# A change to a kernel

A Trainium2 kernel in raw Bass. Each change is traced through the code before it is run; then its result is given, and at the end why.

## The inputs

From the reference program:

~~~python
kernel_name = 'mk_adj_preln_d1_adj_512_8aa2f9'
_drawn_inputs = setup_inputs
def setup_inputs(seed: int = 0):
    np.random.seed(seed)
    _w = jnp.asarray
    def _rec_inputs():
        import jax
        import jax.numpy as jnp
        _gk = jax.random.key(seed)
        x = -0.0002928 + 1 * jax.random.normal(jax.random.fold_in(_gk, 1), (64, 256, 512), jnp.float32)
        _a = jax.random.bernoulli(jax.random.fold_in(_gk, 2), 0.015625, (64, 256, 256))
        _a = jnp.logical_or(_a, jnp.swapaxes(_a, -1, -2))
        _a = jnp.logical_or(_a, jnp.eye(256, dtype=bool))
        adj = _a
        return x, adj
    x, adj = _rec_inputs()
    def _L0_gnn_setup():
        import jax, jax.numpy as jnp
        import numpy as np
        HEAD_NUM = 8
        THRESHOLD = 0.1
        NEG = -10000000000.0
        COS_EPS = 1e-08
        B, S, D = (8, 1024, 512)
        D_OUT = 512
        key = jax.random.key(seed)
        ks = jax.random.split(key, 12)
        embs = jax.random.normal(ks[0], (B, S, D), dtype=jnp.float32)
        lengths = jax.random.randint(ks[1], (B,), S // 2, S + 1)
        pad = jnp.arange(S)[None, :] >= lengths[:, None]
        score_mask = pad[:, :, None] | pad[:, None, :]
        sc = 1.0 / np.sqrt(D)
        mk = lambda k, shp: jax.random.normal(k, shp, dtype=jnp.float32) * sc
        return {'embs': embs, 'score_mask': score_mask, 'map_w': mk(ks[2], (D, D)), 'map_b': jnp.zeros((D,), jnp.float32), 'q_w': mk(ks[3], (D, D)), 'q_b': jnp.zeros((D,), jnp.float32), 'k_w': mk(ks[4], (D, D)), 'k_b': jnp.zeros((D,), jnp.float32), 'gcn_map_w': mk(ks[5], (D_OUT, D)), 'gcn_map_b': jnp.zeros((D_OUT,), jnp.float32), 'gcn_W': jax.random.normal(ks[6], (D_OUT // HEAD_NUM, D_OUT // HEAD_NUM), dtype=jnp.float32) * (1.0 / np.sqrt(D_OUT // HEAD_NUM))}
    _L0_gnn_all = _L0_gnn_setup()
    _L0_gnn_in = {k: v for k, v in _L0_gnn_all.items() if k in ('map_w', 'map_b', 'q_w', 'q_b', 'k_w', 'k_b', 'gcn_map_w', 'gcn_map_b', 'gcn_W', )}
    del _L0_gnn_all
    return {
        "x": x,
        "adj": adj,
        "L0_gnn_map_w": _L0_gnn_in["map_w"],
        "L0_gnn_map_b": _L0_gnn_in["map_b"],
        "L0_gnn_q_w": _L0_gnn_in["q_w"],
        "L0_gnn_q_b": _L0_gnn_in["q_b"],
        "L0_gnn_k_w": _L0_gnn_in["k_w"],
        "L0_gnn_k_b": _L0_gnn_in["k_b"],
        "L0_gnn_gcn_map_w": _L0_gnn_in["gcn_map_w"],
        "L0_gnn_gcn_map_b": _L0_gnn_in["gcn_map_b"],
        "L0_gnn_gcn_W": _L0_gnn_in["gcn_W"],
    }
def setup_inputs(seed=0):
    import zlib
    import numpy as np
    out = dict(_drawn_inputs(seed))
    spreads = {'L0_gnn_map_b': (0.0, 0.8),
     'L0_gnn_q_b': (0.0, 0.8),
     'L0_gnn_k_b': (0.0, 0.8),
     'L0_gnn_gcn_map_b': (0.0, 0.1)}
    factors = {'L0_gnn_map_w': 6.816, 'L0_gnn_q_w': 8.0, 'L0_gnn_k_w': 8.0}
    for name, (base, spread) in spreads.items():
        noise = np.random.default_rng([zlib.crc32(name.encode()), seed]).standard_normal(out[name].shape)
        drawn = base * np.exp(spread * noise) if base else spread * noise
        out[name] = jnp.asarray(drawn.astype(out[name].dtype))
    for name, factor in factors.items():
        out[name] = (out[name] * factor).astype(out[name].dtype)
    return out
~~~

## The kernel

This version passes the check below. Parts that the changes do not touch are left out, as marked.

~~~python
from contextlib import ExitStack
import concourse.bass as bass
from concourse import mybir
ALU = mybir.AluOpType
ACT = mybir.ActivationFunctionType
F32 = mybir.dt.float32
F16 = mybir.dt.float16
I32 = mybir.dt.int32
U8 = mybir.dt.uint8
P = 128
HEADS = 8
BIG = 3.0e38
NEG = -1.0e10
THRESHOLD = 0.1
LN_EPS = 1e-5
COS_EPS = 1e-8
U_H = 2.0**6
U_W = 2.0**6
U_M = 2.0**6
U_QK = 2.0**4
U_V = 2.0**6
U_N = 2.0**8
U_A = 2.0**15
SCORE = 1.0 / (8.0 * U_QK * U_QK)
RSQRT_MAGIC = float(0x5F3759DF - 0x400000)
class Batch:
    def __init__(self, j, c):
        self.j, self.c, self.parity = j, c, c % 2
    def count(self, per, k=0):
        return self.j * (2 * per) + (self.c * per + k)
    def of_parity(self, k):
        return self.j * 16 + (self.c // 2 + k) * 16
    def __add__(self, d):
        return Batch(self.j, self.c + d)
def wait(engine, semaphore, value):
    if isinstance(value, int) and value <= 0:
        return
    engine.wait_ge(semaphore, value)
def gnn_layer(nc, x, adj, wm_t, bm, wq_t, bq, wk_t, bk, wg, bg, gw_t, out):
    NB, S, D = x.shape
    T = S // P
    KC = D // P
    DK = D // HEADS
    VW = DK + 1
    G = 2
    CG = KC // G
    assert T == 2 and KC == 4 and DK == 64 and NB % 2 == 0 and NB >= 8
    x_v = x.rearrange("b (t p) d -> b p t d", p=P)
    out_v = out.rearrange("b (t p) d -> b p t d", p=P)
    adj_v = adj.rearrange("b (t p) s -> b p t s", p=P)
    with ExitStack() as ctx:
        def sb(name, shape, dt):
            return ctx.enter_context(nc.sbuf_tensor(name, shape, dt))
        def sem(name):
            return ctx.enter_context(nc.semaphore(name))
        ident = sb("ident", [P, P], F32)
        head_of = sb("head_of", [P, KC, HEADS], F32)
        w_hi = {n: sb(f"w{n}_hi", [P, KC, D], F16) for n in "mqkv"}
        w_lo = {n: sb(f"w{n}_lo", [P, KC, D], F16) for n in "mqkv"}
        bias = {n: sb(f"bias_{n}", [P, KC], F32) for n in "mqk"}
        bias_raw = {n: sb(f"bias_raw_{n}", [P, KC], F32) for n in "mqk"}
        bias_v = sb("bias_v", [P, D], F32)
        bg_raw = sb("bg_raw", [DK, HEADS], F32)
        gw_sb = sb("gw_sb", [DK, DK], F32)
        stage = [sb(f"stage{i}", [P, KC, D], F32) for i in range(2)]
        wg_sb = sb("wg_sb", [DK, HEADS, D], F32)
        c_three_halves = sb("c_three_halves", [P, 1], F32)
        c_unit_h = sb("c_unit_h", [P, 1], F32)
        c_unit_n = sb("c_unit_n", [P, 1], F32)
        x_in = [sb(f"x_in{i}", [P, T, D], F32) for i in range(2)]
        x_res = [sb(f"x_res{i}", [P, T, D], F32) for i in range(2)]
        adj_in = [sb(f"adj_in{i}", [P, T, S], U8) for i in range(2)]
        stats = sb("stats", [P, T, 6], F32)
        mean_var = sb("mean_var", [P, T, 2], F32)
        neg_mean = sb("neg_mean", [P, T], F32)
        half_var = sb("half_var", [P, T], F32)
        ln_y = sb("ln_y", [P, T], F32)
        ln_t = sb("ln_t", [P, T], F32)
        rstd = sb("rstd", [P, T], F32)
        shift = sb("shift", [P, T], F32)
        h32 = sb("h32", [P, T, D], F32)
        ht_hi = sb("ht_hi", [P, KC, S], F16)
        ht_lo = sb("ht_lo", [P, KC, S], F16)
        m32 = sb("m32", [P, KC, S], F32)
        m_hi = sb("m_hi", [P, KC, S], F16)
        m_lo = sb("m_lo", [P, KC, S], F16)
        m_sq = sb("m_sq", [P, KC, S], F32)
        half_ss = sb("half_ss", [P, T, HEADS], F32)
        rn_y = sb("rn_y", [P, T, HEADS], F32)
        rn_t = sb("rn_t", [P, T, HEADS], F32)
        rnorm = sb("rnorm", [P, T, HEADS], F32)
        rnorm_wide = sb("rnorm_wide", [P, T, HEADS, DK], F32)
        qk32 = {n: sb(f"{n}32", [P, KC, S], F32) for n in "qkn"}
        halves = {n: sb(f"{n}_halves", [P, KC, 2, S], F16) for n in "qkn"}
        left = {n: sb(f"{n}_left", [P, KC, 2, S], F16) for n in "qn"}
        right = {n: sb(f"{n}_right", [P, KC, 2, 2, S], F16) for n in "kn"}
        v32 = sb("v32", [P, T, D], F32)
        v_hi = [sb(f"v_hi{i}", [P, T, HEADS, VW], F16) for i in range(2)]
        v_lo = [sb(f"v_lo{i}", [P, T, HEADS, VW], F16) for i in range(2)]
        fill = [sb(f"fill{i}", [P, T, S], F32) for i in range(2)]
        keep = [sb(f"keep{i}", [P, T], F32) for i in range(2)]
        scores = [sb(f"scores{i}", [P, T, S], F32) for i in range(2)]
        neg_max = [sb(f"neg_max{i}", [P, T], F32) for i in range(2)]
        expo = [sb(f"expo{i}", [P, T, S], F32) for i in range(2)]
        attn = [sb(f"attn{i}", [P, T, S], F32) for i in range(2)]
        at_hi = [sb(f"at_hi{i}", [P, T, S], F16) for i in range(2)]
        at_lo = [sb(f"at_lo{i}", [P, T, S], F16) for i in range(2)]
        z_sum = [sb(f"z_sum{i}", [P, T, HEADS], F32) for i in range(2)]
        o_sb = [sb(f"o_sb{i}", [P, T, HEADS, VW], F32) for i in range(2)]
        den = sb("den", [P, T, HEADS], F32)
        z_unit = sb("z_unit", [P, T, HEADS], F32)
        rden = sb("rden", [P, T, HEADS], F32)
        r_row = sb("r_row", [P, T, HEADS], F32)
        y = [sb(f"y{i}", [P, T, D], F32) for i in range(2)]
        ps_proj = [ctx.enter_context(nc.psum_tensor(f"ps_proj{i}", [P, D], F32)) for i in range(2)]
        ps_s = [ctx.enter_context(nc.psum_tensor(f"ps_s{i}", [P, T, S], F32)) for i in range(2)]
        ps_c = [ctx.enter_context(nc.psum_tensor(f"ps_c{i}", [P, T, S], F32)) for i in range(2)]
        ps_at = ctx.enter_context(nc.psum_tensor("ps_at", [P, T, S], F32))
        ps_o = ctx.enter_context(nc.psum_tensor("ps_o", [P, D], F32))
        ps_o_head = ps_o[:, 0:T * VW].rearrange("p (t w) -> p t w", t=T)
        ps_ss = ps_o[:, 256:256 + T * HEADS].rearrange("p (t h) -> p t h", t=T)
        wts_loaded = {n: sem(f"wts_loaded_{n}") for n in ("m", "q", "k", "g", "b")}
        consts_steps = sem("consts_steps")
        stage_split = sem("stage_split")
        wv_made = sem("wv_made")
        w_hi_made = sem("w_hi_made")
        w_lo_made = sem("w_lo_made")
        bias_made = sem("bias_made")
        v_cols_set = sem("v_cols_set")
        x_loaded = [sem(f"x_loaded{i}") for i in range(2)]
        adj_loaded = [sem(f"adj_loaded{i}") for i in range(2)]
        x_kept = [sem(f"x_kept{i}") for i in range(2)]
        y_stored = [sem(f"y_stored{i}") for i in range(2)]
        stats_made = sem("stats_made")
        meanvar_made = sem("meanvar_made")
        ln_prep = sem("ln_prep")
        ln_step = sem("ln_step")
        h_made = sem("h_made")
        ht_ready = sem("ht_ready")
        ht_hi_made = sem("ht_hi_made")
        ht_lo_made = sem("ht_lo_made")
        m_ready = sem("m_ready")
        m32_made = sem("m32_made")
        m_hi_made = sem("m_hi_made")
        m_lo_made = sem("m_lo_made")
        m_sq_made = sem("m_sq_made")
        ss_ready = sem("ss_ready")
        ss_prep = sem("ss_prep")
        rn_step = sem("rn_step")
        rn_wide_made = sem("rn_wide_made")
        rn_ready = sem("rn_ready")
        n32_made = sem("n32_made")
        n_hi_made = sem("n_hi_made")
        n_lo_made = sem("n_lo_made")
        v_ready = sem("v_ready")
        v32_made = sem("v32_made")
        v_hi_made = sem("v_hi_made")
        v_lo_made = sem("v_lo_made")
        qk_ready = {n: sem(f"{n}_ready") for n in "qk"}
        qk32_made = {n: sem(f"{n}32_made") for n in "qk"}
        qk_hi_made = {n: sem(f"{n}_hi_made") for n in "qk"}
        qk_lo_made = {n: sem(f"{n}_lo_made") for n in "qk"}
        left_stacked = {n: [sem(f"{n}_left_stacked{g}") for g in range(G)] for n in "qn"}
        right_stacked = {n: [sem(f"{n}_right_stacked{g}") for g in range(G)] for n in "kn"}
        mask_made = sem("mask_made")
        s_ready = sem("s_ready")
        masked = sem("masked")
        exp_made = sem("exp_made")
        c_ready = sem("c_ready")
        attn_made = sem("attn_made")
        at_ready = sem("at_ready")
        at_hi_made = sem("at_hi_made")
        at_lo_made = sem("at_lo_made")
        o_ready = sem("o_ready")
        o_copied = sem("o_copied")
        fin_step = sem("fin_step")
        y_scaled = sem("y_scaled")
        y_made = sem("y_made")
        block = ctx.enter_context(nc.Block())
        def pipeline(engine, step, before, after):
            before()
            step(Batch(0, -1), attend=False, project=True, norm=True, finish=False)
            step(Batch(0, 0), attend=True, project=True, norm=True, finish=False)
            step(Batch(0, 1), attend=True, project=True, norm=True, finish=True)
            step(Batch(0, 2), attend=True, project=True, norm=True, finish=True)
            with engine.Fori(0, (NB - 6) // 2) as j:
                step(Batch(j, 3), attend=True, project=True, norm=True, finish=True)
                step(Batch(j, 4), attend=True, project=True, norm=True, finish=True)
            step(Batch(0, NB - 3), attend=True, project=True, norm=True, finish=True)
            step(Batch(0, NB - 2), attend=True, project=True, norm=False, finish=True)
            step(Batch(0, NB - 1), attend=True, project=False, norm=False, finish=True)
            after()
        @block.sync
        def _(sp):
            def load(b):
                sp.dma_start(x_in[b.parity][:, :, :], x_v[b.count(1)]).then_inc(x_loaded[b.parity], 16)
                sp.dma_start(adj_in[b.parity][:, :, :], adj_v[b.count(1)]).then_inc(adj_loaded[b.parity], 16)
            def keep_x(b):
                sp.dma_start(x_res[b.parity][:, :, :], x_in[b.parity][:, :, :]).then_inc(x_kept[b.parity], 16)
            def store(b):
                sp.dma_start(out_v[b.count(1)], y[b.parity][:, :, :]).then_inc(y_stored[b.parity], 16)
            def before():
                load(Batch(0, 0))
                for name, dst, src in (("m", stage[0], wm_t), ("q", stage[1], wq_t)):
                    sp.dma_start(dst[:, :, :], src.rearrange("(k p) f -> p k f", p=P)).then_inc(wts_loaded[name], 16)
                for n, src in (("m", bm), ("q", bq), ("k", bk)):
                    sp.dma_start(bias_raw[n][:, :], src).then_inc(wts_loaded["b"], 16)
                sp.dma_start(bg_raw[:, :], bg).then_inc(wts_loaded["b"], 16)
                sp.dma_start(gw_sb[:, :], gw_t).then_inc(wts_loaded["g"], 16)
                sp.dma_start(wg_sb[:, :, :], wg.rearrange("(h d) k -> d h k", d=DK)).then_inc(wts_loaded["g"], 16)
                sp.wait_ge(stage_split, 1)
                sp.dma_start(stage[0][:, :, :], wk_t.rearrange("(k p) f -> p k f", p=P)).then_inc(wts_loaded["k"], 16)
            def stack_left(name, g):
                chunks = slice(CG * g, CG * (g + 1))
                for e in range(2):
                    for half in range(2):
                        sp.dma_start(left[name][half * DK:(half + 1) * DK, chunks, e, :],
                                     halves[name][e * DK:(e + 1) * DK, chunks, half, :]).then_inc(left_stacked[name][g], 16)
            def stack_right(name, g):
                chunks = slice(CG * g, CG * (g + 1))
                for e in range(2):
                    for rows in (slice(0, DK), slice(DK, P)):
                        sp.dma_start(right[name][rows, chunks, e, :, :],
                                     halves[name][e * DK:(e + 1) * DK, chunks, :, :]).then_inc(right_stacked[name][g], 16)
            def step(b, attend, project, norm, finish):
                n, n2, o = b + 1, b + 2, b + (-1)
                if attend:
                    wait(sp, qk_lo_made["q"], b.count(2, 2))
                    stack_left("q", 1)
                if norm:
                    if attend:
                        wait(sp, mask_made, n.count(1, 1))
                    load(n2)
                if project:
                    wait(sp, qk_lo_made["k"], n.count(2, 1))
                    stack_right("k", 0)
                    wait(sp, qk_lo_made["q"], n.count(2, 1))
                    stack_left("q", 0)
                    wait(sp, n_lo_made, n.count(2, 1))
                    stack_left("n", 0)
                    stack_right("n", 0)
                if finish:
                    wait(sp, y_made, o.count(1, 1))
                    store(o)
                if project:
                    if not finish:
                        sp.wait_ge(x_loaded[n.parity], 16)
                    keep_x(n)
                    wait(sp, n_lo_made, n.count(2, 2))
                    stack_left("n", 1)
                    stack_right("n", 1)
                    wait(sp, qk_lo_made["k"], n.count(2, 2))
                    stack_right("k", 1)
            def after():
                last = Batch(0, NB - 1)
                wait(sp, y_made, last.count(1, 1))
                store(last)
                for parity in range(2):
                    sp.wait_ge(y_stored[parity], 16 * (NB // 2))
            pipeline(sp, step, before, after)
        @block.tensor
        def _(pe):
            def three_passes(dst, st_hi, st_lo, mv_hi, mv_lo, start, stop):
                nc.tensor.matmul(dst, st_hi, mv_hi, start=start, stop=False)
                nc.tensor.matmul(dst, st_hi, mv_lo, start=False, stop=False)
                return nc.tensor.matmul(dst, st_lo, mv_hi, start=False, stop=stop)
            def project_rows(n_w, src_hi, src_lo, bank, g, half):
                c = CG * g + half
                cols = slice(c * P, (c + 1) * P)
                for k in range(KC):
                    mm = three_passes(bank[:, half * S:(half + 1) * S], w_hi[n_w][:, k, cols], w_lo[n_w][:, k, cols],
                                      src_hi[:, k, :], src_lo[:, k, :], k == 0, k == KC - 1)
                return mm
            def piece_m(n, g, half):
                if half == 0 and g == 0:
                    wait(pe, ht_lo_made, n.count(2, 2))
                    wait(pe, qk32_made["q"], n.count(2, 0))
                mm = project_rows("m", ht_hi, ht_lo, ps_proj[g], g, half)
                if half == 1:
                    mm.then_inc(m_ready, 1)
            def piece_v(n, t, half):
                if half == 0 and t == 0:
                    wait(pe, m32_made, n.count(2, 1))
                if half == 0 and t == 1:
                    wait(pe, qk32_made["q"], n.count(2, 1))
                rows = slice(t * P, (t + 1) * P)
                for k in (2 * half, 2 * half + 1):
                    mm = three_passes(ps_proj[0][:, :], ht_hi[:, k, rows], ht_lo[:, k, rows],
                                      w_hi["v"][:, k, :], w_lo["v"][:, k, :], k == 0, k == KC - 1)
                if half == 1:
                    mm.then_inc(v_ready, 1)
            def piece_k(n, g, half):
                if half == 0 and g == 0:
                    wait(pe, m_lo_made, n.count(2, 2))
                if half == 0 and g == 1:
                    wait(pe, v32_made, n.count(2, 2))
                mm = project_rows("k", m_hi, m_lo, ps_proj[1 - g], g, half)
                if half == 1:
                    mm.then_inc(qk_ready["k"], 1)
            def piece_q(n, g, half):
                if half == 0 and g == 0:
                    wait(pe, v32_made, n.count(2, 1))
                if half == 0 and g == 1:
                    wait(pe, qk32_made["k"], n.count(2, 2))
                mm = project_rows("q", m_hi, m_lo, ps_proj[0], g, half)
                if half == 1:
                    mm.then_inc(qk_ready["q"], 1)
            PIECES = [(piece_m, 0), (piece_m, 1), (piece_v, 0), (piece_k, 0),
                      (piece_q, 0), (piece_v, 1), (piece_k, 1), (piece_q, 1)]
            def transpose_h(b, t):
                wait(pe, h_made, b.count(2, t + 1))
                if t == 0:
                    wait(pe, n32_made, b.count(2, 0))
                else:
                    wait(pe, ht_lo_made, b.count(2, 1))
                for k in range(KC):
                    mm = nc.tensor.transpose(ps_proj[1][:, k * P:(k + 1) * P], h32[:, t, k * P:(k + 1) * P], ident[:, :])
                mm.then_inc(ht_ready, 1)
            def sum_squares(n, attend):
                wait(pe, m_sq_made, n.count(2, 2))
                if attend:
                    wait(pe, o_copied, (n + (-1)).count(8, 3))
                for t in range(T):
                    for c in range(KC):
                        mm = nc.tensor.matmul(ps_ss[:, t, :], m_sq[:, c, t * P:(t + 1) * P], head_of[:, c, :],
                                              start=(c == 0), stop=(c == KC - 1))
                mm.then_inc(ss_ready, 1)
            def spread_norms(n, g):
                if g == 0:
                    wait(pe, rn_wide_made, n.count(1, 1))
                    wait(pe, qk32_made["k"], n.count(2, 1))
                else:
                    wait(pe, n32_made, n.count(2, 1))
                wide = rnorm_wide[:, :, :, :].rearrange("p t h d -> p t (h d)")
                for half in range(CG):
                    c = CG * g + half
                    for t in range(T):
                        mm = nc.tensor.transpose(ps_proj[1][:, half * S + t * P:half * S + (t + 1) * P],
                                                 wide[:, t, c * P:(c + 1) * P], ident[:, :])
                mm.then_inc(rn_ready, 1)
            def gram(dst, l, r, h):
                c, e = h // 2, h % 2
                for t in range(T):
                    for half in range(2):
                        mm = nc.tensor.matmul(dst[:, t, :], l[:, c, e, t * P:(t + 1) * P], r[:, c, e, half, :],
                                              start=(half == 0), stop=(half == 1))
                return mm
            def score(b, h):
                if h % 4 == 0:
                    wait(pe, left_stacked["q"][h // 4], b.count(64, 64))
                    wait(pe, right_stacked["k"][h // 4], b.count(64, 64))
                wait(pe, masked, b.count(8, h - 1))
                gram(ps_s[h % 2], left["q"], right["k"], h).then_inc(s_ready, 1)
            def cosine(b, h):
                if h % 4 == 0:
                    wait(pe, left_stacked["n"][h // 4], b.count(64, 64))
                    wait(pe, right_stacked["n"][h // 4], b.count(64, 64))
                wait(pe, attn_made, b.count(8, h - 1))
                gram(ps_c[h % 2], left["n"], right["n"], h).then_inc(c_ready, 1)
            def transpose_attn(b, h):
                wait(pe, attn_made, b.count(8, h + 1))
                wait(pe, at_lo_made, b.count(8, h))
                for t in range(T):
                    for u in range(T):
                        mm = nc.tensor.transpose(ps_at[:, u, t * P:(t + 1) * P], attn[h % 2][:, t, u * P:(u + 1) * P],
                                                 ident[:, :])
                mm.then_inc(at_ready, 1)
            def weigh_values(b, h, ss_in_bank):
                a = b.parity
                if h == 0:
                    wait(pe, v_lo_made, b.count(2, 2))
                wait(pe, at_lo_made, b.count(8, h + 1))
                wait(pe, o_copied, b.count(8, h))
                if ss_in_bank:
                    wait(pe, ss_prep, (b + 1).count(2, 1))
                for t in range(T):
                    rows = slice(t * P, (t + 1) * P)
                    for u in range(T):
                        mm = three_passes(ps_o_head[:, t, :], at_hi[h % 2][:, u, rows], at_lo[h % 2][:, u, rows],
                                          v_hi[a][:, u, h, :], v_lo[a][:, u, h, :], u == 0, u == T - 1)
                mm.then_inc(o_ready, 1)
            def before():
                pe.wait_ge(wts_loaded["g"], 32)
                folded = [ps_proj[0][:, :], ps_proj[1][:, :], ps_s[0][:, :, :].rearrange("p t s -> p (t s)"),
                          ps_s[1][:, :, :].rearrange("p t s -> p (t s)")]
                for k in range(KC):
                    for h in range(HEADS):
                        mm = nc.tensor.matmul(folded[k][:, h * DK:(h + 1) * DK], wg_sb[:, h, k * P:(k + 1) * P],
                                              gw_sb[:, :], start=True, stop=True)
                    mm.then_inc(wv_made, 1)
                pe.wait_ge(wts_loaded["b"], 64)
                for h in range(HEADS):
                    mm = nc.tensor.matmul(ps_o[:, h * DK:(h + 1) * DK], bg_raw[:, h:h + 1].to_broadcast([DK, P]),
                                          gw_sb[:, :], start=True, stop=True)
                mm.then_inc(wv_made, 1)
                pe.wait_ge(consts_steps, 4)
                pe.wait_ge(w_lo_made, 4)
                pe.wait_ge(bias_made, 5)
                for t in range(T):
                    transpose_h(Batch(0, 0), t)
            def step(b, attend, project, norm, finish):
                n, n2 = b + 1, b + 2
                for h in range(HEADS):
                    following = (b, h + 1) if h + 1 < HEADS else (n, 0)
                    fill_bank = attend if h + 1 < HEADS else project
                    if fill_bank:
                        score(*following)
                    if attend:
                        transpose_attn(b, h)
                    if project and h == 3:
                        sum_squares(n, attend)
                    if norm and h == 7:
                        transpose_h(n2, 0)
                    piece, g = PIECES[h]
                    if project:
                        piece(n, g, 0)
                    if fill_bank:
                        cosine(*following)
                    if norm and h == 7:
                        transpose_h(n2, 1)
                    if project:
                        piece(n, g, 1)
                    if project and h in (4, 5):
                        spread_norms(n, h - 4)
                    if attend:
                        weigh_values(b, h, project and h == 3)
            pipeline(pe, step, before, lambda: None)
        @block.scalar
        def _(act):
            UQ = U_QK / (U_M * U_W)
            def add_bias(n, name, scale, g, ready, dst, made):
                bank = ps_proj[{"m": g, "k": 1 - g, "q": 0}[name]]
                wait(act, ready, n.count(2, g + 1))
                for half in range(CG):
                    c = CG * g + half
                    ins = nc.scalar.activation(dst[:, c, :], bank[:, half * S:(half + 1) * S], ACT.Identity,
                                               bias=bias[name][:, c:c + 1], scale=scale)
                ins.then_inc(made, 1)
            def normalise(b, t):
                wait(act, ln_step, b.count(14, 14))
                if t == 0:
                    wait(act, ht_ready, b.count(2, 0))
                nc.scalar.activation(h32[:, t, :], x_in[b.parity][:, t, :], ACT.Relu, bias=shift[:, t:t + 1],
                                     scale=rstd[:, t:t + 1]).then_inc(h_made, 1)
            def split_ht(b, t):
                wait(act, ht_ready, b.count(2, t + 1))
                wait(act, v_ready, b.count(2, 0))
                nc.scalar.activation(ht_hi[:, :, t * P:(t + 1) * P], ps_proj[1][:, :].rearrange("p (k s) -> p k s", k=KC),
                                     ACT.Copy).then_inc(ht_hi_made, 1)
            def split_v(n, t):
                wait(act, v32_made, n.count(2, t + 1))
                wait(act, o_ready, n.count(8, -8))
                nc.scalar.activation(v_hi[n.parity][:, t, :, 0:DK], v32[:, t, :].rearrange("p (h d) -> p h d", d=DK),
                                     ACT.Copy).then_inc(v_hi_made, 1)
            def widen_norms(n):
                wait(act, rn_step, n.count(13, 13))
                nc.scalar.activation(rnorm_wide[:, :, :, :].rearrange("p t h d -> p (t h) d"),
                                     rnorm[:, :, :].rearrange("p t h -> p (t h)").unsqueeze(2).to_broadcast([P, T * HEADS, DK]),
                                     ACT.Copy).then_inc(rn_wide_made, 1)
            def exponentials(b, h):
                wait(act, masked, b.count(8, h + 1))
                wait(act, attn_made, b.count(8, h - 1))
                for t in range(T):
                    ins = nc.scalar.activation(expo[h % 2][:, t, :], scores[h % 2][:, t, :], ACT.Exp,
                                               bias=neg_max[h % 2][:, t:t + 1], scale=-1.0,
                                               accum_out=z_sum[b.parity][:, t, h:h + 1])
                ins.then_inc(exp_made, 1)
            def split_at(b, h):
                wait(act, at_ready, b.count(8, h + 1))
                wait(act, o_ready, b.count(8, h - 1))
                nc.scalar.activation(at_hi[h % 2][:, :, :], ps_at[:, :, :], ACT.Copy, scale=U_A).then_inc(at_hi_made, 1)
            def copy_o(b, h):
                wait(act, o_ready, b.count(8, h + 1))
                if h == 0:
                    wait(act, y_made, b.count(1, -1))
                nc.scalar.activation(o_sb[b.parity][:, :, h, :], ps_o_head, ACT.Relu).then_inc(o_copied, 1)
            def before():
                for i, name in enumerate("mqk"):
                    act.wait_ge(wts_loaded[name], 16)
                    nc.scalar.activation(w_hi[name][:, :, :], stage[i % 2][:, :, :], ACT.Copy,
                                         scale=U_W).then_inc(w_hi_made, 1)
                act.wait_ge(wv_made, 4)
                for k in range(KC):
                    src = ps_proj[k][:, :] if k < 2 else ps_s[k - 2][:, :, :].rearrange("p t s -> p (t s)")
                    nc.scalar.activation(w_hi["v"][:, k, :], src, ACT.Copy, scale=U_W).then_inc(w_hi_made, 1)
                for t in range(T):
                    normalise(Batch(0, 0), t)
                split_ht(Batch(0, 0), 0)
            def step(b, attend, project, norm, finish):
                n, n2 = b + 1, b + 2
                for h in range(HEADS):
                    following = (b, h + 1) if h + 1 < HEADS else (n, 0)
                    if h == 0 and project:
                        split_ht(n, 1)
                    if h == 0 and attend:
                        add_bias(b, "q", UQ, 1, qk_ready["q"], qk32["q"], qk32_made["q"])
                    if project and h in (1, 2):
                        if h == 1:
                            wait(act, n32_made, n.count(2, 0))
                        add_bias(n, "m", U_M / (U_H * U_W), h - 1, m_ready, m32, m32_made)
                    if project and h in (4, 7):
                        add_bias(n, "k", UQ, h // 7, qk_ready["k"], qk32["k"], qk32_made["k"])
                    if project and h == 5:
                        add_bias(n, "q", UQ, 0, qk_ready["q"], qk32["q"], qk32_made["q"])
                    if h == 0 and finish:
                        copy_o(b + (-1), HEADS - 1)
                    if h > 0 and attend:
                        copy_o(b, h - 1)
                    if attend:
                        split_at(b, h)
                    if norm and h == 7:
                        split_ht(n2, 0)
                    if attend if h + 1 < HEADS else project:
                        exponentials(*following)
                    if project and h in (3, 6):
                        split_v(n, h // 6)
                    if project and h == 4:
                        widen_norms(n)
                    if norm and h == 6:
                        for t in range(T):
                            normalise(n2, t)
            pipeline(act, step, before, lambda: copy_o(Batch(0, NB - 1), HEADS - 1))
        @block.vector
        def _(dve):
# ... lines 525 to 547 left out
            def split_ht(b, t):
                wait(dve, ht_hi_made, b.count(2, t + 1))
                nc.vector.tensor_tensor(ht_lo[:, :, t * P:(t + 1) * P], ps_proj[1][:, :].rearrange("p (k s) -> p k s", k=KC),
                                        ht_hi[:, :, t * P:(t + 1) * P], ALU.subtract).then_inc(ht_lo_made, 1)
            def half_of(src, g):
                return src[:, CG * g:CG * (g + 1), :]
            def split_m_hi(n, g):
                wait(dve, m32_made, n.count(2, g + 1))
                if g == 0:
                    wait(dve, qk_ready["k"], n.count(2, 0))
                nc.vector.tensor_copy(half_of(m_hi, g), half_of(m32, g)).then_inc(m_hi_made, 1)
            def split_qk(n, name, g):
                high, low = half_of(halves[name], g)[:, :, 0, :], half_of(halves[name], g)[:, :, 1, :]
                wait(dve, qk32_made[name], n.count(2, g + 1))
                nc.vector.tensor_copy(high, half_of(qk32[name], g)).then_inc(qk_hi_made[name], 1)
                wait(dve, qk_hi_made[name], n.count(2, g + 1))
                nc.vector.tensor_tensor(low, half_of(qk32[name], g), high, ALU.subtract).then_inc(qk_lo_made[name], 1)
            def v_bias(n, t):
                wait(dve, v_ready, n.count(2, t + 1))
                wait(dve, v_lo_made, n.count(2, 0))
                nc.vector.scalar_tensor_tensor(out=v32[:, t, :], in0=ps_proj[0][:, :], scalar=U_V / (U_H * U_W),
                                               in1=bias_v[:, :], op0=ALU.mult, op1=ALU.add).then_inc(v32_made, 1)
            def squares_out(n):
                wait(dve, ss_ready, n.count(1, 1))
                wait(dve, rn_step, n.count(13, 0))
                nc.vector.tensor_scalar(half_ss[:, :, :], ps_ss, 0.5, 0.5 * (COS_EPS * U_M)**2, ALU.mult,
                                        ALU.max).then_inc(ss_prep, 1)
                wait(dve, ss_prep, n.count(2, 1))
                nc.vector.tensor_scalar(rn_y[:, :, :].bitcast(I32), half_ss[:, :, :].bitcast(I32), -0.5, RSQRT_MAGIC,
                                        ALU.mult, ALU.add).then_inc(ss_prep, 1)
            def unit_vectors(n, g):
                wait(dve, rn_ready, n.count(2, g + 1))
                wait(dve, n_lo_made, n.count(2, g))
                nc.vector.tensor_tensor(half_of(qk32["n"], g), half_of(m32, g),
                                        ps_proj[1][:, :].rearrange("p (c s) -> p c s", c=CG), ALU.mult).then_inc(n32_made, 1)
                wait(dve, n32_made, n.count(2, g + 1))
                nc.vector.tensor_copy(half_of(halves["n"], g)[:, :, 0, :], half_of(qk32["n"], g)).then_inc(n_hi_made, 1)
            def mask_scores(b, h):
                if h == 0:
# ... lines 587 to 598 left out
            def threshold(b, h):
                wait(dve, exp_made, b.count(8, h + 1))
                wait(dve, c_ready, b.count(8, h + 1))
                wait(dve, at_ready, b.count(8, h - 1))
                nc.vector.scalar_tensor_tensor(out=attn[h % 2][:, :, :], in0=ps_c[h % 2][:, :, :],
                                               scalar=THRESHOLD * U_N * U_N, in1=expo[h % 2][:, :, :],
                                               op0=ALU.is_gt, op1=ALU.mult).then_inc(attn_made, 1)
            def split_at(b, h):
                wait(dve, at_hi_made, b.count(8, h + 1))
                nc.vector.scalar_tensor_tensor(out=at_lo[h % 2][:, :, :], in0=ps_at[:, :, :], scalar=U_A,
                                               in1=at_hi[h % 2][:, :, :], op0=ALU.mult, op1=ALU.subtract)\
                    .then_inc(at_lo_made, 1)
            def row_factors(b):
# ... lines 612 to 616 left out
                for t in range(T):
                    ins = nc.vector.scalar_tensor_tensor(out=den[:, t, :], in0=o_sb[a][:, t, :, DK], scalar=keep[a][:, t:t + 1],
                                                         in1=z_unit[:, t, :], op0=ALU.mult, op1=ALU.add)
                ins.then_inc(fin_step, 1)
# ... lines 621 to 626 left out
            def before():
# ... lines 628 to 643 left out
                for c in range(KC):
                    ins = nc.vector.memset(head_of[DK:P, c, 2 * c + 1:2 * c + 2], 1.0)
                ins.then_inc(bias_made, 1)
                dve.wait_ge(wts_loaded["b"], 64)
# ... lines 648 to 653 left out
            def step(b, attend, project, norm, finish):
                n, n2 = b + 1, b + 2
                for h in range(HEADS):
                    following = (b, h + 1) if h + 1 < HEADS else (n, 0)
                    fill_bank = attend if h + 1 < HEADS else project
                    if project and h == 0:
                        split_ht(n, 1)
                    if project and h in (3, 6):
                        v_bias(n, h // 6)
                    if project and h == 5:
                        unit_vectors(n, 0)
                    if fill_bank:
                        mask_scores(*following)
                    if attend:
                        split_at(b, h)
                    if attend and h == 0:
                        split_qk(b, "q", 1)
                    if project and h in (1, 2):
                        split_m_hi(n, h - 1)
                    if project and h == 3:
                        squares_out(n)
                    if project and h in (4, 7):
                        split_qk(n, "k", h // 7)
                    if project and h == 5:
                        split_qk(n, "q", 0)
                    if norm and h == 7:
                        split_ht(n2, 0)
                    if fill_bank:
                        threshold(*following)
                    if project and h == 6:
                        unit_vectors(n, 1)
                    if finish and h == 1:
                        row_factors(b + (-1))
                    if norm and h == 4:
                        layer_norm(n2)
            pipeline(dve, step, before, lambda: row_factors(Batch(0, NB - 1)))
        @block.gpsimd
        def _(pool):
# ... lines 692 to 694 left out
            def rsqrt(semaphore, b, per, yv, half, tmp, made, unit):
                shape = list(yv.shape)
                steps = 0
                def done(ins):
                    nonlocal steps
                    ins.then_inc(semaphore, 1)
                    steps += 1
                    wait(pool, semaphore, b.count(per, steps))
                def const(c):
                    return c[:, 0:1].to_broadcast([P, shape[1]]) if len(shape) == 2 else c[:, 0:1].to_broadcast([P, shape[1]])
                for _ in range(3):
                    done(nc.gpsimd.tensor_tensor(tmp, yv, yv, ALU.mult))
# ... lines 707 to 710 left out
            def keep_rows(n):
                a = n.parity
                nc.gpsimd.tensor_scalar(keep[a][:, :], adj_in[a][:, :, 0], -1.0, 1.0, ALU.mult, ALU.add)
            def masks(n):
                a = n.parity
                if isinstance(n.j, int):
                    wait(pool, adj_loaded[a], n.of_parity(1))
                else:
                    pool.wait_ge(adj_loaded[a], adj_count[a])
                    pool.reg_add(adj_count[a], adj_count[a], 16)
                nc.gpsimd.tensor_scalar(fill[a][:, :, :], adj_in[a][:, :, :], NEG / SCORE, None, ALU.mult).then_inc(mask_made, 1)
            def half_of(src, g):
                return src[:, CG * g:CG * (g + 1), :]
            def split_m(n, g):
                wait(pool, m_hi_made, n.count(2, g + 1))
                nc.gpsimd.tensor_tensor(half_of(m_sq, g), half_of(m32, g), half_of(m32, g), ALU.mult).then_inc(m_sq_made, 1)
                nc.gpsimd.tensor_tensor(half_of(m_lo, g), half_of(m32, g), half_of(m_hi, g), ALU.subtract).then_inc(m_lo_made, 1)
            def norms(n):
                flat = "p t h -> p (t h)"
                wait(pool, ss_prep, n.count(2, 2))
                wait(pool, rn_wide_made, n.count(1, 0))
                rsqrt(rn_step, n, 13, rn_y[:, :, :].rearrange(flat), half_ss[:, :, :].rearrange(flat),
                      rn_t[:, :, :].rearrange(flat), rnorm[:, :, :].rearrange(flat), c_unit_n)
            def split_v(n, t):
                wait(pool, v_hi_made, n.count(2, t + 1))
                nc.gpsimd.tensor_tensor(v_lo[n.parity][:, t, :, 0:DK], v32[:, t, :].rearrange("p (h d) -> p h d", d=DK),
                                        v_hi[n.parity][:, t, :, 0:DK], ALU.subtract).then_inc(v_lo_made, 1)
            def layer_norm(b):
                wait(pool, ln_prep, b.count(3, 3))
                wait(pool, h_made, b.count(2, 0))
                rsqrt(ln_step, b, 14, ln_y[:, :], half_var[:, :], ln_t[:, :], rstd[:, :], c_unit_h)
                wait(pool, ln_step, b.count(14, 13))
                nc.gpsimd.tensor_tensor(shift[:, :], neg_mean[:, :], rstd[:, :], ALU.mult).then_inc(ln_step, 1)
            def split_n(n, g):
                wait(pool, n_hi_made, n.count(2, g + 1))
                nc.gpsimd.tensor_tensor(half_of(halves["n"], g)[:, :, 1, :], half_of(qk32["n"], g),
                                        half_of(halves["n"], g)[:, :, 0, :], ALU.subtract).then_inc(n_lo_made, 1)
            def scale_rows(b):
                a = b.parity
                wait(pool, fin_step, b.count(5, 5))
                wait(pool, y_stored[a], b.of_parity(0))
                nc.gpsimd.tensor_tensor(y[a][:, :, :].rearrange("p t (h d) -> p (t h) d", d=DK),
                                        o_sb[a][:, :, :, 0:DK].rearrange("p t h d -> p (t h) d"),
                                        r_row[:, :, :].rearrange("p t h -> p (t h)").unsqueeze(2).to_broadcast([P, T * HEADS, DK]),
                                        ALU.mult).then_inc(y_scaled, 1)
            def add_residual(b):
                a = b.parity
                wait(pool, y_scaled, b.count(1, 1))
                wait(pool, x_kept[a], b.of_parity(1))
                nc.gpsimd.tensor_tensor(y[a][:, :, :], y[a][:, :, :], x_res[a][:, :, :], ALU.add).then_inc(y_made, 1)
            def before():
# ... lines 762 to 765 left out
                for i in range(2):
                    nc.gpsimd.memset(v_hi[i][:, :, :, DK:VW], 1.0)
                    ins = nc.gpsimd.memset(v_lo[i][:, :, :, DK:VW], 0.0)
                ins.then_inc(v_cols_set, 1)
                pool.wait_ge(consts_steps, 2)
                nc.gpsimd.affine_select(out=ident[:, :], in_=ident[:, :], compare_op=ALU.not_equal, fill=1.0, base=0,
                                        pattern=[[-1, P]], channel_multiplier=1).then_inc(consts_steps, 1)
                for c in range(KC):
                    ins = nc.gpsimd.memset(head_of[0:DK, c, 2 * c:2 * c + 1], 1.0)
                ins.then_inc(consts_steps, 1)
                pool.wait_ge(consts_steps, 4)
# ... lines 777 to 779 left out
            def step(b, attend, project, norm, finish):
                n, n2 = b + 1, b + 2
                for h in range(HEADS):
                    if project and h == 0:
                        if attend:
                            wait(pool, x_kept[b.parity], b.of_parity(1))
                        masks(n)
                    if project and h in (1, 2):
                        split_m(n, h - 1)
                    if project and h == 3:
                        norms(n)
                        split_v(n, 0)
                    if finish and h == 4:
                        scale_rows(b + (-1))
                    if project and h in (5, 7):
                        split_n(n, h // 7)
                    if project and h == 5:
                        keep_rows(n)
                    if norm and h == 5:
                        layer_norm(n2)
                    if project and h == 6:
                        split_v(n, 1)
                    if finish and h == 6:
                        add_residual(b + (-1))
            def after():
                scale_rows(Batch(0, NB - 1))
                add_residual(Batch(0, NB - 1))
            pipeline(pool, step, before, after)
def kernel(x, adj, L0_gnn_map_w, L0_gnn_map_b, L0_gnn_q_w, L0_gnn_q_b, L0_gnn_k_w, L0_gnn_k_b,
# ... lines 809 to 827 left out
    args = [nc.dram_tensor(name, a.shape, mybir.dt.from_np(a.dtype), kind="ExternalInput").ap()
            for name, a in arrays.items()]
    result = nc.dram_tensor("result", arrays["in_x"].shape, F32, kind="ExternalOutput").ap()
# ... lines 831 to 834 left out
~~~

## The check

Each version is built for the chip and then run in the instruction-level simulator with its race detector on. The run must end, and the outputs must be finite and agree with the reference within bounds. A version can fail by a data race, a semaphore race, a deadlock, NaN or inf, wrong values, a read of memory that it has not written, or a refusal by the build. The simulator fills memory that was never written with NaN and refuses most reads of bytes that still belong to an earlier tile.

## Change 1, to the kernel above

~~~diff
--- before.py
+++ after.py
@@ -160,8 +160,9 @@
         qk32_made = {n: sem(f"{n}32_made") for n in "qk"}
         qk_hi_made = {n: sem(f"{n}_hi_made") for n in "qk"}
         qk_lo_made = {n: sem(f"{n}_lo_made") for n in "qk"}
-        left_stacked = {n: [sem(f"{n}_left_stacked{g}") for g in range(G)] for n in "qn"}
-        right_stacked = {n: [sem(f"{n}_right_stacked{g}") for g in range(G)] for n in "kn"}
+        q_stacked = [[sem(f"q_stacked{g}{e}") for e in range(2)] for g in range(G)]
+        k_stacked = [[sem(f"k_stacked{g}{e}") for e in range(2)] for g in range(G)]
+        n_stacked = [[sem(f"n_stacked{g}{e}") for e in range(2)] for g in range(G)]
         mask_made = sem("mask_made")
         s_ready = sem("s_ready")
         masked = sem("masked")
@@ -210,35 +211,38 @@
                 sp.dma_start(wg_sb[:, :, :], wg.rearrange("(h d) k -> d h k", d=DK)).then_inc(wts_loaded["g"], 16)
                 sp.wait_ge(stage_split, 1)
                 sp.dma_start(stage[0][:, :, :], wk_t.rearrange("(k p) f -> p k f", p=P)).then_inc(wts_loaded["k"], 16)
-            def stack_left(name, g):
+            def stack_left(name, g, e, stacked):
                 chunks = slice(CG * g, CG * (g + 1))
-                for e in range(2):
-                    for half in range(2):
-                        sp.dma_start(left[name][half * DK:(half + 1) * DK, chunks, e, :],
-                                     halves[name][e * DK:(e + 1) * DK, chunks, half, :]).then_inc(left_stacked[name][g], 16)
-            def stack_right(name, g):
+                for half in range(2):
+                    sp.dma_start(left[name][half * DK:(half + 1) * DK, chunks, e, :],
+                                 halves[name][e * DK:(e + 1) * DK, chunks, half, :]).then_inc(stacked[g][e], 16)
+            def stack_right(name, g, e, stacked):
                 chunks = slice(CG * g, CG * (g + 1))
-                for e in range(2):
-                    for rows in (slice(0, DK), slice(DK, P)):
-                        sp.dma_start(right[name][rows, chunks, e, :, :],
-                                     halves[name][e * DK:(e + 1) * DK, chunks, :, :]).then_inc(right_stacked[name][g], 16)
+                for rows in (slice(0, DK), slice(DK, P)):
+                    sp.dma_start(right[name][rows, chunks, e, :, :],
+                                 halves[name][e * DK:(e + 1) * DK, chunks, :, :]).then_inc(stacked[g][e], 16)
             def step(b, attend, project, norm, finish):
                 n, n2, o = b + 1, b + 2, b + (-1)
                 if attend:
                     wait(sp, qk_lo_made["q"], b.count(2, 2))
-                    stack_left("q", 1)
+                    for e in range(2):
+                        stack_left("q", 1, e, q_stacked)
                 if norm:
                     if attend:
                         wait(sp, mask_made, n.count(1, 1))
                     load(n2)
                 if project:
                     wait(sp, qk_lo_made["k"], n.count(2, 1))
-                    stack_right("k", 0)
+                    for e in range(2):
+                        stack_right("k", 0, e, k_stacked)
                     wait(sp, qk_lo_made["q"], n.count(2, 1))
-                    stack_left("q", 0)
+                    stack_left("q", 0, 0, q_stacked)
                     wait(sp, n_lo_made, n.count(2, 1))
-                    stack_left("n", 0)
-                    stack_right("n", 0)
+                    for e in range(2):
+                        if e == 1:
+                            stack_left("q", 0, e, q_stacked)
+                        stack_left("n", 0, e, n_stacked)
+                        stack_right("n", 0, e, n_stacked)
                 if finish:
                     wait(sp, y_made, o.count(1, 1))
                     store(o)
@@ -247,10 +251,12 @@
                         sp.wait_ge(x_loaded[n.parity], 16)
                     keep_x(n)
                     wait(sp, n_lo_made, n.count(2, 2))
-                    stack_left("n", 1)
-                    stack_right("n", 1)
+                    for e in range(2):
+                        stack_left("n", 1, e, n_stacked)
+                        stack_right("n", 1, e, n_stacked)
                     wait(sp, qk_lo_made["k"], n.count(2, 2))
-                    stack_right("k", 1)
+                    for e in range(2):
+                        stack_right("k", 1, e, k_stacked)
             def after():
                 last = Batch(0, NB - 1)
                 wait(sp, y_made, last.count(1, 1))
@@ -346,15 +352,14 @@
                                               start=(half == 0), stop=(half == 1))
                 return mm
             def score(b, h):
-                if h % 4 == 0:
-                    wait(pe, left_stacked["q"][h // 4], b.count(64, 64))
-                    wait(pe, right_stacked["k"][h // 4], b.count(64, 64))
+                if h % 4 < 2:
+                    wait(pe, q_stacked[h // 4][h % 2], b.count(32, 32))
+                    wait(pe, k_stacked[h // 4][h % 2], b.count(32, 32))
                 wait(pe, masked, b.count(8, h - 1))
                 gram(ps_s[h % 2], left["q"], right["k"], h).then_inc(s_ready, 1)
             def cosine(b, h):
-                if h % 4 == 0:
-                    wait(pe, left_stacked["n"][h // 4], b.count(64, 64))
-                    wait(pe, right_stacked["n"][h // 4], b.count(64, 64))
+                if h % 4 < 2:
+                    wait(pe, n_stacked[h // 4][h % 2], b.count(64, 64))
                 wait(pe, attn_made, b.count(8, h - 1))
                 gram(ps_c[h % 2], left["n"], right["n"], h).then_inc(c_ready, 1)
             def transpose_attn(b, h):
~~~

### Trace

1. Hunks in the diff's order.
- Semaphores: `left_stacked` and `right_stacked` (8 in all) become `q_stacked`, `k_stacked` and `n_stacked`, each [g][e] (12 in all).
- `stack_left` and `stack_right` take `e` and a semaphore table. Each call issues two DMAs from `halves` into `left` or `right`, with 16 per DMA.
- The SP `step` loops over `e`. The `e == 1` part of `stack_left("q", 0, ...)` moves below `wait(sp, n_lo_made, n.count(2, 1))`, and the other stacks stay between the same waits.
- The PE `score` waits at `h % 4 < 2` on q and k with `count(32, 32)`. `cosine` waits once, on `n_stacked`, with `count(64, 64)`.

2. Names and indices. The printed code has no remaining use of `left_stacked` or `right_stacked`. `q_stacked[h // 4][h % 2]` is [0][0] for h=0, [0][1] for h=1, [1][0] for h=4 and [1][1] for h=5. The declared lists are 2 by 2, with g outermost, matching `stacked[g][e]`. Counting every printed `sem(...)` gives 79 in all, against the 256 on the core that the Trainium skill's overview states, of which some are reserved. No SBUF or PSUM tensor is added.

3. Totals per batch.
- q: one call per (g, e), two DMAs, 32.
- k: one call, two DMAs, 32.
- n: left plus right, four DMAs, 64.

`Batch(0,0).count(32,32)` is 32, `Batch(0,1)` gives 64 and `Batch(j,3)` gives 64j+128. With NB=64 the loop has 29 trips, so j=28 at c=4 is batch 60 and the wait is 64·28+160=1952=32·61. The last batch, 63, waits for 2048=32·64. For n the last wait is 4096=64·64. Each is the exact total through its own batch, on both loop and tail forms.

4. Does each gram have its bytes? `gram` uses `c, e = h // 2, h % 2`. The chunks of group g are 2g and 2g+1, so group 0 holds heads 0 to 3.
- Head 0 (c=0, e=0) waits on [0][0].
- Head 1 (c=0, e=1) waits on [0][1].
- Head 2 (c=1, e=0) is covered by head 0's wait, because each DMA moves both chunks.
- Head 3 (c=1, e=1) is covered by head 1's wait.
- Heads 4 to 7 repeat this with g=1.

Both partition halves of `left` are written (`half` 0 and 1), as are both row slices of `right`, so all 128 contraction rows exist. The PE takes heads in order, hence the earlier wait precedes heads 2 and 3.

5. Can a partial count satisfy a wait? The Trainium skill's DMA page warns that DMAs sharing a semaphore fill each other's counts, and an intermediate value does not say which bytes landed. Within one batch the waits ask for the sum of all DMAs on the semaphore, so none can be missing. The hazard would be the next batch's increments arriving before the earlier batch's wait. For `q_stacked[0][1]` of n, the wait is in `score(n, 1)` at step n, h=0. The next increments need `qk_lo_made["q"]` of n+1, which needs `qk32_made["q"]`, then `qk_ready["q"]` from `piece_q` at h=4 of the same PE step, after that wait. The chain orders them.

6. The same question for the other semaphores.
- `k_stacked[0][1]`: wait at h=0; `piece_k` g=0 of the next batch is at h=3.
- `k_stacked[1][1]`: `score(b, 5)` is issued at h=4; `piece_k` g=1 is at h=6.
- `q_stacked[1][1]`: wait also at h=4; `piece_q` g=1 is at h=7.
- `n_stacked[0][1]`: `cosine(b, 1)` is at h=0. The next increments follow `n_lo_made`, `n_hi_made` and `rn_ready` from `spread_norms(n, 0)` at h=4.
- `n_stacked[1][1]`: `cosine(b, 5)` is inside h=4; `spread_norms(n, 1)` comes at the end of h=5.

The e=0 waits come one head earlier. Every wait precedes the signal that lets its next increment be issued.

7. Are `halves` rewritten before the e=1 DMAs have read them? `split_qk` has no direct wait on the stacks, so the PE must carry it. For q group 0, DVE rewrites `halves["q"]` only after `qk32_made["q"]` of n+1, which follows `piece_q` at h=4, after `score(n, 1)` waited for both e=1 DMAs. For k group 0 the relation is h=0 before h=3; for k group 1, h=4 before h=6; for q group 1, h=4 before h=7. For n group 1, DVE's high-half copy comes after `rn_ready` at h=5, while `cosine(b, 5)` waited at h=4. Pool's low half follows the high half. The later wait of the odd head still sits ahead of every rewriter.

8. Can the stacks overwrite rows that the PE still reads? `left["q"]` group 0 is last read by `score(b, 3)`, issued at h=2, before `piece_q` at h=4; the Trainium skill's TensorE page says matmuls complete in program order, so `qk_ready` covers it. `right["k"]` group 0 is released from `piece_k` at h=3, again after h=2. `right["k"]` group 1 is last read by `score(b, 7)`, placed before the pieces of h=6, and `piece_k` g=1 increments at the end of h=6. `left["q"]` group 1 follows `piece_q` at h=7.

9. The tightest one is n group 1: `cosine(b, 7)` runs at h=6, but `rn_ready` g=1 already came at h=5. Could `stack_left("n", 1, ...)` pass it? On DVE, `threshold(b, 7)` at h=6 waits `c_ready` for `b.count(8, 8)` and precedes `unit_vectors(n, 1)` in the stream. `n32_made`, `n_hi_made` and `n_lo_made` come afterwards, and SP waits `n_lo_made` at `n.count(2, 2)`. Thus the cosine has finished before the DMA is issued.

10. Does moving q e=1 behind `n_lo_made` make a cycle? `n_lo_made(n, 1)` needs `unit_vectors(n, 0)`, DVE h=5, and PE up to `spread_norms` at h=4 of step b. In that stretch the PE needs only batch b stacks, up to group 1, issued in the previous SP step or at this step's head (`stack_left("q", 1, ...)`). The first user of n's q e=1 is `score(n, 1)` in the next step. In the prologue, b=-1, `score(0, 0)` at h=7 needs e=0 only; `cosine(0, 0)` needs n e=0. SP issues q e=1 before any later wait, so no wait stands on its own consequence. `qk_lo_made["q"]` was already awaited, so the moved DMA reads finished halves.

11. DMA operands keep their slices: 64 partitions, steps through dim 0 only, fp16 on both sides, so no cast on HWDGE. The final batch's stacks are all awaited by heads 0, 1, 4 and 5. The left-out parts of `mask_scores` and `before` do not show a use of the renamed semaphores; that cannot be checked.

12. No fault follows from the printed lines. The riskiest new access is the odd heads' read of `left["n"]` and `right["n"]` group 1 with the later wait. It is closed by `wait(pe, n_stacked[h // 4][h % 2], b.count(64, 64))` for the read, and by `threshold`'s `c_ready` wait for the next overwrite. The forecast is a pass.

Verdict before the run: it passes the check (chance of passing: 93 in 100).

### Result

The version passed the check.

## Why change 1 passed

A near version was refused by the build:

~~~text
AssertionError: Cannot rearrange SBTensorHandle or PSumTensorHandle across different partitions
  line 258, in _: pipeline(sp, step, before, after)
  line 182, in pipeline: step(Batch(0, -1), attend=False, project=True, norm=True, finish=False)
  line 234, in step: stack_right("k", 0)
  line 221, in stack_right: sp.dma_start(right[name][:, chunks, e, :, :].rearrange("(r p) c f s -> r p c f s", r=2),
~~~

From that version to this one (the hunks that bear on the fault; 3 others are left out):

~~~diff
--- before.py
+++ after.py
@@ -211,19 +212,20 @@
                 sp.wait_ge(stage_split, 1)
                 sp.dma_start(stage[0][:, :, :], wk_t.rearrange("(k p) f -> p k f", p=P)).then_inc(wts_loaded["k"], 16)
-            def stack_left(name, g):
+            def stack_left(name, g, e, stacked):
                 chunks = slice(CG * g, CG * (g + 1))
-                for e in range(2):
-                    sp.dma_start(left[name][:, chunks, e, :].rearrange("(f p) c s -> f p c s", f=2),
-                                 halves[name][e * DK:(e + 1) * DK, chunks, :, :].rearrange("p c f s -> f p c s")).then_inc(left_stacked[name][g], 16)
-            def stack_right(name, g):
+                for half in range(2):
+                    sp.dma_start(left[name][half * DK:(half + 1) * DK, chunks, e, :],
+                                 halves[name][e * DK:(e + 1) * DK, chunks, half, :]).then_inc(stacked[g][e], 16)
+            def stack_right(name, g, e, stacked):
                 chunks = slice(CG * g, CG * (g + 1))
-                for e in range(2):
-                    sp.dma_start(right[name][:, chunks, e, :, :].rearrange("(r p) c f s -> r p c f s", r=2),
-                                 halves[name][e * DK:(e + 1) * DK, chunks, :, :].unsqueeze(0).to_broadcast([2, DK, CG, 2, S])).then_inc(right_stacked[name][g], 16)
+                for rows in (slice(0, DK), slice(DK, P)):
+                    sp.dma_start(right[name][rows, chunks, e, :, :],
+                                 halves[name][e * DK:(e + 1) * DK, chunks, :, :]).then_inc(stacked[g][e], 16)
             def step(b, attend, project, norm, finish):
                 n, n2, o = b + 1, b + 2, b + (-1)
                 if attend:
                     wait(sp, qk_lo_made["q"], b.count(2, 2))
-                    stack_left("q", 1)
+                    for e in range(2):
+                        stack_left("q", 1, e, q_stacked)
                 if norm:
                     if attend:
@@ -345,13 +353,12 @@
                 return mm
             def score(b, h):
-                if h % 4 == 0:
-                    wait(pe, left_stacked["q"][h // 4], b.count(32, 32))
-                    wait(pe, right_stacked["k"][h // 4], b.count(32, 32))
+                if h % 4 < 2:
+                    wait(pe, q_stacked[h // 4][h % 2], b.count(32, 32))
+                    wait(pe, k_stacked[h // 4][h % 2], b.count(32, 32))
                 wait(pe, masked, b.count(8, h - 1))
                 gram(ps_s[h % 2], left["q"], right["k"], h).then_inc(s_ready, 1)
             def cosine(b, h):
-                if h % 4 == 0:
-                    wait(pe, left_stacked["n"][h // 4], b.count(32, 32))
-                    wait(pe, right_stacked["n"][h // 4], b.count(32, 32))
+                if h % 4 < 2:
+                    wait(pe, n_stacked[h // 4][h % 2], b.count(64, 64))
                 wait(pe, attn_made, b.count(8, h - 1))
                 gram(ps_c[h % 2], left["n"], right["n"], h).then_inc(c_ready, 1)
~~~

The near version was refused over an operand shape in `stack_right`; this change keeps the row slices of the kernel above, which already built. For each `e`, the near version built one DMA over all 128 rows and split them with `rearrange("(r p) c f s -> r p c f s", r=2)`. The build stopped there: "Cannot rearrange SBTensorHandle or PSumTensorHandle across different partitions". The traceback names `stack_right("k", 0)` in the first step, where `attend=False` skips the earlier `stack_left`. Its `left` form, `"(f p) c s -> f p c s"`, would likely meet the same assertion (not run).

The rule comes from the message. The Trainium skill's DMA page agrees on the hardware side: for an SBUF operand of a DMA, the partition is taken from dim 0 only. Here each DMA takes a plain 64-row slice, `for rows in (slice(0, DK), slice(DK, P))` and `left[name][half * DK:(half + 1) * DK, chunks, e, :]`.

Separate DMAs, with a semaphore for each `e`, need a recount. Per (g, e), q and k each get two DMAs, 32, and n gets four, 64. The waits `count(32, 32)` and `count(64, 64)` ask for exactly those totals, and `h % 4 < 2` makes head 1 or 5 wait before head 3 or 7 reads the same `e`. For `n` group 1, `threshold` waits `c_ready` before `unit_vectors(n, 1)`, which leads to the next overwrite.

The trace in hindsight. The forecast was right. Steps 3 to 10 decided it: the totals 32, 32 and 64, the order of each wait before the next increment, and `threshold` before `unit_vectors(n, 1)`. Step 11 named the 64-partition slices, which is what the near version's message turns on, though it gave it one line. Recounted: 79 semaphores; trip j=28 at c=4 is batch 60, and 64·28+160=1952; the last batch waits for 2048, and 4096 for n. Steps 7 and 9 do not write out `n` group 0, but `spread_norms(n, 0)` at h=4 comes after heads 1 and 3. Step 11 left open whether left-out lines use the removed names; the pass shows that no such use stops the build.

To carry over. When DMAs that copy partition blocks are regrouped, check that each SBUF operand is a plain row slice rather than a rearrange that splits the partition dim, then recount increments per semaphore against each wait and check that the wait precedes the signal that releases the next increments.
